# A change to a kernel

A Trainium2 kernel in raw Bass. Each change is traced through the code before it is run; then its result is given, and at the end why.

## The inputs

From the reference program:

~~~python
kernel_name = 'mk_early_fusion_d1_tok_img512_r4_7e329e'
~~~

The reference program's inputs, by name, type and shape:

~~~text
x: float32 [8, 1, 128, 128]
txt: float32 [8, 128, 128]
L0_tok_W1_w: float32 [128, 256]
L0_tok_W1_b: float32 [128]
L0_tok_W1_sw: float32 [128, 256]
L0_tok_W1_sb: float32 [128]
L0_tok_W2_w: float32 [128, 256]
L0_tok_W2_b: float32 [128]
L0_tok_W2_sw: float32 [128, 256]
L0_tok_W2_sb: float32 [128]
L0_tok_W3_w: float32 [128, 128]
L0_tok_W3_b: float32 [128]
L0_tok_eps_in1: float32 [256]
L0_tok_eps_out1: float32 [128]
L0_tok_eps_in2: float32 [256]
L0_tok_eps_out2: float32 [128]
L0_attn_Wq: float32 [128, 256]
L0_attn_bq: float32 [256]
L0_attn_Wk: float32 [128, 256]
L0_attn_bk: float32 [256]
L0_attn_Wv: float32 [128, 128]
L0_attn_bv: float32 [128]
L0_ffn_gate_w: float32 [8, 128]
L0_ffn_w1: float32 [8, 512, 128]
L0_ffn_w2: float32 [8, 128, 512]
L0_ffn_w3: float32 [8, 512, 128]
L0_ffn_sw1: float32 [512, 128]
L0_ffn_sw2: float32 [128, 512]
~~~

## The kernel

This version passes the check below. Parts that the changes do not touch are left out, as marked.

~~~python
import math
import numpy as np
import concourse.bass as bass
from concourse import mybir
from contextlib import ExitStack
B, IMG_SIDE, PATCH = 8, 128, 16
SIDE = IMG_SIDE // PATCH
N_IMG, N_TXT = SIDE * SIDE, 128
SEQ = N_IMG + N_TXT
D = 128
T = B * SEQ // 128
PAIRS = B // 2
TJ = 3
PT = TJ * 128
HEADS, DH = 8, 16
HS = 2 * HEADS
HSC = 8
LAM = 0.5
KC = PATCH * PATCH // 128
E, I = 8, 512
IC = I // 128
SLOT_TILES = (B * SEQ + E * 127) // 128
EPS = 1e-5
NPART = 3
K_PARTS = (0, 1, 2, 0, 1, 0)
Q_PARTS = (0, 0, 0, 1, 1, 2)
SROWS = 16 * len(K_PARTS)
SHALF = SEQ - 128
# ... lines 29 to 40 left out
def build_kernel(nc, xT, txt, wn, npack, rows, wpack, cpack, w13, w2, out):
# ... lines 42 to 47 left out
    split_dram = nc.dram_tensor("split_scratch", [4 * PAIRS, NPART, 128, PT], BF16, kind="Internal").ap()
# ... lines 49 to 51 left out
    with ctx:
        def sb(name, shape, dt=F32):
            return ctx.enter_context(nc.sbuf_tensor(name, shape, dt))
        def sem(name):
            return ctx.enter_context(nc.semaphore(name))
        bank = [ctx.enter_context(nc.psum_tensor(f"bank{i}", [128, 512], F32)) for i in range(8)]
        NST = 3
# ... lines 59 to 74 left out
        def C(name):
            return c_sb[:, CC[name]]
        def N(name):
            return np_sb[:, NC_[name]]
        ident = C("ident")
# ... lines 80 to 86 left out
        bq4 = sb("bq4", [128, 2])
# ... lines 88 to 102 left out
        NF = 4
        f_ring = sb("f_ring", [128, NF, PT])
        r1, r1v = sb("r1", [128, PT]), sb("r1v", [128, PT])
        parts = sb("parts", [128, NF, NPART, PT], BF16)
# ... lines 107 to 115 stand in the diff
        rs = sb("rs", [128, TJ, HS])
        o1 = sb("o1", [128, TJ, HS, DH])
        o2 = sb("o2", [128, TJ * D])
        lg = sb("lg", [128, T, E])
        mxl = sb("mxl", [128, T])
        oh = sb("oh", [128, T, E])
# ... lines 122 to 127 stand in the diff
        incl = sb("incl", [128, E])
        base = sb("base", [128, E])
        one8 = sb("one8", [128, E])
# ... lines 131 to 136 left out
        spaces = {"stack": [words, 0], "exp": [p_ring[:, :, :, :, :].rearrange("p a g s q -> p (a g s q)"), 0]}
# ... lines 138 to 146 left out
        xs = carve("exp", NX, XW)
        xsT = carve("exp", 2, D)
# ... lines 149 to 156 left out
        ld_x, ld_wn, ld_rows, ld_wp, ld_c, ld_txt, ld_np = [sem(f"ld_{n}") for n in ("x", "wn", "rows", "wp", "c", "txt", "np")]
        ld_exp = sem("ld_exp")
        dve_step, pool_step, act_step = sem("dve_step"), sem("pool_step"), sem("act_step")
        noise_done, diag_done, eo_mm = sem("noise_done"), sem("diag_done"), sem("eo_mm")
        noisy = sem("noisy")
        tok_mm = sem("tok_mm")
        gm_done = sem("gm_done")
        ex_done = sem("ex_done")
        act_done = sem("act_done")
        h_mm = sem("h_mm")
        hn_ready = sem("hn_ready")
        tr_done = sem("tr_done")
        hnT_done = sem("hnT_done")
        bq_done = sem("bq_done")
        misc_ready = sem("misc_ready")
        out_read = sem("out_read")
        f_done = sem("f_done")
        hi_done = sem("hi_done")
        split_done = [sem(f"split_done{i}") for i in range(NF)]
        split_wr = [sem(f"split_wr{i}") for i in range(NF)]
        stack_ld = [[sem(f"stack_ld{i}{c}") for c in range(2)] for i in range(NST)]
        max_ld = [[sem(f"max_ld{i}{c}") for c in range(2)] for i in range(NST)]
        init_done = sem("init_done")
# ... lines 180 to 186 stand in the diff
        zero_done, xs_zeroed, scattered = sem("zero_done"), sem("xs_zeroed"), sem("scattered")
        sh_mm, sh_act, sh_y, sh_add = [sem(n) for n in ("sh_mm", "sh_act", "sh_y", "sh_add")]
        xs_ld = [sem(f"xs_ld{i}") for i in range(NX)]
        x_tr, x_cp, up_a, up_b, silu_done, gated, g_tr, g_cp, y_mm, y_cp = [sem(n) for n in (
            "x_tr", "x_cp", "up_a", "up_b", "silu_done", "gated", "g_tr", "g_cp", "y_mm", "y_cp")]
# ... lines 192 to 205 stand in the diff
        UP_BANKS, GT_BANK, XT_BANK, Y_BANKS, RANK_BANK = ((2, 3), (6, 7)), 1, 4, (5, 0), 4
        def mbank(item):
            return bank[6 + misc_no[item] % 2]
        def evacuated(item):
            kind, p, n = item
            if kind == "proj":
                return (f_done, 4 * p + n + 1) if n < 4 else (v_done, p + 1)
            return (mx_evac, 2 * p + n + 1) if kind == "max" else (out_read, TJ * p + n + 1)
        def batches(j):
            return {0: [(0, 128, 0)], 1: [(0, SHALF, 0), (SHALF, 128 - SHALF, 1)], 2: [(0, 128, 1)]}[j]
        block = ctx.enter_context(nc.Block())
        @block.sync
        def _(sp):
            sp.dma_start(np_sb[:, :], npack).then_inc(ld_np, 16)
            sp.dma_start(c_sb[:, :], cpack).then_inc(ld_c, 16)
            sp.dma_start(wn_sb, wn).then_inc(ld_wn, 16)
            sp.dma_start(x_sb, xT).then_inc(ld_x, 16)
            sp.dma_start(rows_sb[:, :, :], rows.to_broadcast([128, 2, 128])).then_inc(ld_rows, 16)
            sp.dma_start(wp_sb[:, :], wpack).then_inc(ld_wp, 16)
            for b in range(B):
                p, odd = divmod(b, 2)
                if odd:
                    sp.dma_start(h[:, TJ * p + 2, :], txt[b, :, :]).then_inc(ld_txt, 16)
                else:
                    sp.dma_start(h[N_IMG:128, TJ * p, :], txt[b, 0:128 - N_IMG, :]).then_inc(ld_txt, 16)
                    sp.dma_start(h[0:SHALF, TJ * p + 1, :], txt[b, 128 - N_IMG:128, :]).then_inc(ld_txt, 16)
            def store_parts(r):
# ... lines 233 to 274 stand in the diff
                sp.dma_start(w13_sb[:, e, :, :], w13[e, :, :, :]).then_inc(ld_exp, 16)
                sp.dma_start(w2_sb[:, e, :, :], w2[e, :, :, :]).then_inc(ld_exp, 16)
            def load_xs(t):
                if t >= NX:
                    sp.wait_ge(x_tr, t - NX + 1)
                    sp.wait_ge(id_done, t - NX + 1)
                sp.dma_start(xs[:, t % NX, :], xs_dram[128 * t:128 * (t + 1), :]).then_inc(xs_ld[t % NX], 16)
            base_v = base_dram.rearrange("(t p) d -> p t d", p=128)
            for tc in range(2):
                sp.wait_ge(sh_add, tc + 1)
                sp.dma_start(base_v[:, 4 * tc:4 * tc + 4, :], h[:, 4 * tc:4 * tc + 4, :]).then_inc(base_st, 16)
            sp.wait_ge(scattered, 16 * T)
            for t in range(NX):
                load_xs(t)
            sp.wait_ge(sh_add, 3)
            sp.dma_start(base_v[:, 8:12, :], h[:, 8:12, :]).then_inc(base_st, 16)
# ... lines 291 to 293 left out
        def _(pool):
            steps = [0]
            def link(ins):
                steps[0] += 1
                ins.then_inc(pool_step, 1)
                pool.wait_ge(pool_step, steps[0])
# ... lines 300 to 302 left out
            def ones_rows(b):
                if b == NST - 1:
                    pool.wait_ge(h_mm, 2)
                pool.memset(k_st[b][SROWS:SROWS + NPART, :, :], 1.0).then_inc(ones_done, 1)
                pool.wait_ge(ones_done, b + 1)
            def split(r):
                pool.wait_ge(f_done, r + 1)
                pool.wait_ge(hi_done, r + 1)
                f, pr = f_ring[:, r % NF, :], parts[:, r % NF, :, :]
                link(pool.tensor_tensor(r1[:, :], f, pr[:, 0, :], ALU.subtract))
# ... lines 313 to 339 stand in the diff
                pool.indirect_dma_start(out=xs_dram, out_offset=bass.IndirectOffsetOnAxis(ap=slot_u[:, t:t + 1], axis=0),
                                        in_=hn[:, t, :], in_offset=None).then_inc(scattered, 16)
            def index(t):
                return bass.IndirectOffsetOnAxis(ap=id_u[:, t:t + 1], axis=0)
            def gather_base(t):
# ... lines 345 to 350 left out
                pool.indirect_dma_start(out=y_base[:, t % NY, :], out_offset=None, in_=base_dram, in_offset=index(t),
                                        bounds_check=B * SEQ - 1, oob_is_err=False).then_inc(based[t % NY], 16)
            gather_base(0)
            gather_base(1)
            for t in range(SLOT_TILES):
                pool.wait_ge(y_cp, t + 1)
                pool.indirect_dma_start(out=out, out_offset=index(t), in_=y_sb[:, t % NY, :], in_offset=None,
                                        bounds_check=B * SEQ - 1, oob_is_err=False).then_inc(stored[t % NY], 16)
# ... lines 359 to 363 left out
        def _(act):
            for half in range(2):
                act.wait_ge(gm_done, half + 1)
                c = slice(HALF_TOK * half, HALF_TOK * (half + 1))
                act.activation(ex[:, c], gm[:, c], ACT.Exp).then_inc(ex_done, 1)
            def copy_hnT(n):
# ... lines 370 to 414 stand in the diff
            evac_max(0, 1)
# ... lines 416 to 435 stand in the diff
            copy_hnT(PAIRS + 2)
            def gelu(k):
                act.wait_ge(sh_mm, k + 1)
# ... lines 439 to 441 left out
                act.activation(a_sh[:, tc % 2, ic, :], bank[SH_BANKS[k % 4]][:, :], ACT.Gelu).then_inc(sh_act, 1)
            for k in range(4):
                gelu(k)
            copy_hnT(PAIRS + 3)
            for k in range(4, 3 * IC):
                gelu(k)
            def silu(t):
# ... lines 449 to 451 left out
                act.activation(sA[:, t % 2, :], bank[UP_BANKS[0][t % 2]][:, :], ACT.Silu).then_inc(silu_done, 1)
            def copy_gT(t):
# ... lines 454 to 456 left out
                act.activation(gT[:, t % 2, :], bank[GT_BANK][:, :], ACT.Copy).then_inc(g_cp, 1)
# ... lines 458 to 463 left out
        def _(dve):
            steps = [0]
            def link(ins):
                steps[0] += 1
                ins.then_inc(dve_step, 1)
                dve.wait_ge(dve_step, steps[0])
# ... lines 470 to 482 left out
            dve.wait_ge(ld_c, 16)
            for m in range(2):
                dve.tensor_scalar(diag[:, m, :], ident, noise[:, 4 + m:5 + m], None, ALU.mult).then_inc(diag_done, 1)
            dve.wait_ge(ld_wn, 16)
            dve.wait_ge(eo_mm, 1)
            for m, wdst in enumerate((w1n, w2n)):
# ... lines 489 to 492 left out
                dve.tensor_tensor(wdst[:, :, :], wt[:, :, :], wn_sb[:, 2 * m, :, :], ALU.add).then_inc(noisy, 1)
# ... lines 494 to 497 left out
            dve.tensor_scalar(bq4[:, :], N("bq"), DH ** -0.5, None, ALU.mult).then_inc(bq_done, 1)
# ... lines 499 to 502 left out
            for half in range(2):
                c = slice(HALF_TOK * half, HALF_TOK * (half + 1))
                dve.wait_ge(tok_mm, 2 * half + 1)
                dve.tensor_scalar(gm[:, c], bank[3 * half][:, 0:HALF_TOK], bn_[:, 0:1], 20.0, ALU.add, ALU.min).then_inc(gm_done, 1)
            def mish(half):
# ... lines 508 to 513 left out
                link(dve.tensor_scalar(mr[:, c], mu[:, c], 2.0, None, ALU.add))
                link(dve.reciprocal(ex[:, c], mr[:, c]))
                link(dve.tensor_tensor(mu[:, c], mu[:, c], ex[:, c], ALU.mult))
                dve.tensor_tensor(g_sb[:, c], mu[:, c], inner[:, c], ALU.mult).then_inc(act_done, 1)
            hv = h[:, :, :].rearrange("p (a j) d -> p a j d", j=TJ)
            def image_tokens(half):
                dve.wait_ge(h_mm, half + 1)
                n = PAIRS // 2
                for odd in range(2):
                    q = slice(64 * odd, 64 * odd + 64)
                    pb = peb[q, :].rearrange("p (a d) -> p a d", a=1).to_broadcast([64, n, D])
                    link(dve.tensor_tensor(hv[q, n * half:n * (half + 1), odd, :], bank[2 + 3 * half][q, 0:n * D].rearrange("p (a d) -> p a d", a=n), pb, ALU.add))
# ... lines 526 to 532 left out
            def ln_scale(t0, t1):
                link(dve.tensor_scalar(ve[:, t0:t1], mv[:, t0:t1, 1], EPS, None, ALU.add))
                rsqrt(rstd[:, t0:t1], ve[:, t0:t1], ln_u[:, t0:t1])
# ... lines 536 to 578 stand in the diff
                o2v = o2[:, :].rearrange("p (a x) -> p a x", a=2 * TJ)
                link(dve.tensor_tensor(o2v, ov[:, :, 0, :], ov[:, :, 1, :], ALU.add))
                link(dve.tensor_tensor(hp, hp, o2v, ALU.add))
                ln_stats(TJ * p, TJ * (p + 1))
            mish(0)
            image_tokens(0)
            dve.wait_ge(ld_txt, 16 * 3 * PAIRS)
# ... lines 586 to 617 stand in the diff
            link(dve.tensor_reduce(mxl[:, :], lg[:, :, :], AX.X, ALU.max))
            def wide(ap):
                return ap.rearrange("p (t a) -> p t a", a=1).to_broadcast([128, T, E])
            def over_tiles(ap):
                return ap.rearrange("p (a e) -> p a e", a=1).to_broadcast([128, T, E])
            link(dve.tensor_tensor(oh[:, :, :], lg[:, :, :], wide(mxl[:, :]), ALU.is_ge))
            link(dve.tensor_tensor(oh[:, :, :], oh[:, :, :], over_tiles(C("prio")), ALU.mult))
# ... lines 625 to 628 left out
            link(dve.tensor_reduce(cnt[:, :], bank[RANK_BANK][:, 256:256 + T * E].rearrange("p (t e) -> p e t", e=E), AX.X, ALU.add))
            link(dve.tensor_scalar(cnt[:, :], cnt[:, :], 127.0, None, ALU.add))
# ... lines 631 to 633 left out
            link(dve.tensor_tensor_scan(incl[:, :], one8[:, :], tiles_e[:, :], 0.0, ALU.mult, ALU.add))
            link(dve.tensor_tensor(base[:, :], incl[:, :], tiles_e[:, :], ALU.subtract))
            link(dve.tensor_scalar(base[:, :], base[:, :], 128.0, None, ALU.mult))
            link(dve.tensor_tensor(lg[:, :, :], bank[RANK_BANK][:, 128:128 + T * E].rearrange("p (t e) -> p t e", e=E), over_tiles(base[:, :]), ALU.add))
            link(dve.tensor_tensor(lg[:, :, :], lg[:, :, :], oh[:, :, :], ALU.mult))
            link(dve.tensor_reduce(slot_f[:, :], lg[:, :, :], AX.X, ALU.add))
# ... lines 640 to 646 left out
            for tc in range(3):
                dve.wait_ge(sh_y, tc + 1)
                hv4 = h[:, 4 * tc:4 * tc + 4, :].rearrange("p t d -> p (t d)")
                dve.tensor_tensor(hv4, bank[SY_BANKS[tc]][:, :], hv4, ALU.add).then_inc(sh_add, 1)
            def take_x(t):
# ... lines 652 to 656 left out
                dve.tensor_copy(xsT[:, t % 2, :], bank[XT_BANK][:, 0:D]).then_inc(x_cp, 1)
            def gate(t):
# ... lines 659 to 662 left out
                dve.tensor_tensor(gate_sb[:, t % 2, :], bank[UP_BANKS[1][t % 2]][:, :], sA[:, t % 2, :], ALU.mult).then_inc(gated, 1)
            def add_base(t):
# ... lines 665 to 668 left out
                dve.tensor_tensor(y_sb[:, t % NY, :], bank[Y_BANKS[t % 2]][:, 0:D], y_base[:, t % NY, :], ALU.add).then_inc(y_cp, 1)
# ... lines 670 to 678 left out
        def _(pe):
            pe.wait_ge(ld_c, 16)
# ... lines 681 to 685 left out
            for half in range(2):
                for m, wsrc in enumerate((w1n, w2n)):
                    pe.wait_ge(noisy, m + 1)
                    for kc in range(KC):
                        ins = pe.matmul(bank[3 * half + m][:, 0:HALF_TOK], wsrc[:, kc, :], x_sb[:, kc, HALF_TOK * half:HALF_TOK * (half + 1)],
                                        start=(kc == 0), stop=(kc == KC - 1))
                    ins.then_inc(tok_mm, 1)
            def image_tokens(half):
                pe.wait_ge(act_done, half + 1)
                pe.wait_ge(ld_wp, 16)
                for b in range(B // 2):
                    p, odd = divmod(b, 2)
                    at = HALF_TOK * half + N_IMG * b
                    ins = pe.matmul(bank[2 + 3 * half][64 * odd:64 * odd + 64, D * p:D * (p + 1)], g_sb[:, at:at + N_IMG], W("w3"), start=True, stop=True)
                ins.then_inc(h_mm, 1)
            def transposes(n):
                pe.wait_ge(hn_ready, TJ * (n + 1))
                if n >= 2:
                    pe.wait_ge(hnT_done, n - 1)
                if n >= PAIRS and n < PAIRS + 2:
                    pe.wait_ge(s_max, TJ * HEADS * PAIRS)
                for i in range(TJ):
                    ins = pe.transpose(bank[n % 2][:, 128 * i:128 * (i + 1)], hn[:, TJ * (n % PAIRS) + i, 0:D], ident)
                ins.then_inc(tr_done, 1)
            image_tokens(0)
            def wait_bank(item):
# ... lines 712 to 727 stand in the diff
            def score(p, hd, j):
                g = TJ * (HEADS * p + hd) + j
# ... lines 730 to 736 stand in the diff
                    for r0, rn, bb in batches(j):
                        ins = pe.matmul(bank[g % 2][r0:r0 + rn, SEQ * s:SEQ * (s + 1)],
                                        q_st[p % NST][0:SROWS, 2 * hd + s, 128 * j + r0:128 * j + r0 + rn],
                                        k_st[p % NST][0:SROWS, 2 * hd + s, SEQ * bb:SEQ * (bb + 1)], start=True, stop=True)
# ... lines 741 to 757 stand in the diff
                    for r0, rn, bb in batches(j):
                        ins = pe.matmul(bank[2 + g % 2][r0:r0 + rn, SEQ * s:SEQ * (s + 1)],
# ... lines 760 to 792 stand in the diff
            for g in range(TJ * HEADS):
                if g == GH + 3:
                    max_rows(0, 0)
                score(0, g // TJ, g % TJ)
            max_rows(0, 1)
            for p in range(PAIRS):
                nxt = [(p + 1, a // TJ, a % TJ) for a in range(TJ * HEADS)] if p + 1 < PAIRS else []
                for hd in range(HEADS):
                    half = 2 * p + hd // 4
                    ahead = nxt[4 * hd:4 * hd + 4]
                    for j in range(TJ):
# ... lines 804 to 826 stand in the diff
                    ins = pe.matmul(bank[RANK_BANK][:, E * t:E * (t + 1)], hnT[:, 128 * t:128 * (t + 1)], W("gate"), start=True, stop=True)
                if t1 == T:
                    ins.then_inc(lg_mm, 1)
            def sh_hidden(k):
                tc, ic = divmod(k, IC)
                pe.wait_ge(hnT_done, PAIRS + (4 * tc + 3) // TJ + 1)
                if k >= 4:
                    pe.wait_ge(sh_act, k - 3)
                elif k < 2:
                    pe.wait_ge(exp_done, TJ * HEADS * PAIRS)
                else:
                    pe.wait_ge(out_read, TJ * PAIRS)
                pe.matmul(bank[SH_BANKS[k % 4]][:, :], W("sw1")[:, 128 * ic:128 * (ic + 1)], hnT[:, 512 * tc:512 * (tc + 1)], start=True, stop=True)\
                    .then_inc(sh_mm, 1)
            def sh_out(tc):
                pe.wait_ge(sh_act, IC * (tc + 1))
                if tc == 0:
                    pe.wait_ge(av_free[1], 2 * PAIRS)
                if tc >= 2:
                    pe.wait_ge(sh_add, tc - 1)
                for i in range(4):
                    for ic in range(IC):
# ... lines 849 to 864 stand in the diff
            pe.matmul(rank, tri_b[:, :], ohv, start=True, stop=False)
# ... lines 866 to 872 stand in the diff
            def turn_x(t):
                pe.wait_ge(xs_ld[t % NX], 16 * (t // NX + 1))
                if t >= 1:
# ... lines 876 to 878 left out
                pe.transpose(bank[XT_BANK][:, 0:D], xs[:, t % NX, 0:D], ident).then_inc(x_tr, 1)
            def up(t, e, m):
# ... lines 881 to 885 left out
                pe.matmul(bank[UP_BANKS[m][t % 2]][:, :], xsT[:, t % 2, :], w13_sb[:, bass.ds(e, 1), m, :].rearrange("p a i -> p (a i)"), start=True, stop=True)\
                    .then_inc(up_b if m else up_a, 1)
            def turn_g(t):
# ... lines 889 to 891 left out
                for c in range(IC):
                    ins = pe.transpose(bank[GT_BANK][:, 128 * c:128 * (c + 1)], gate_sb[:, t % 2, 128 * c:128 * (c + 1)], ident)
# ... lines 894 to 911 left out
            for t in range(SLOT_TILES):
# ... lines 913 to 916 left out
                nxt = expert_of(t + 1) if t + 1 < SLOT_TILES else None
# ... lines 918 to 965 left out
~~~

## The check

Each version is built for the chip and then run in the instruction-level simulator with its race detector on. The run must end, and the outputs must be finite and agree with the reference within bounds. A version can fail by a data race, a semaphore race, a deadlock, NaN or inf, wrong values, a read of memory that it has not written, or a refusal by the build. The simulator fills memory that was never written with NaN and refuses most reads of bytes that still belong to an earlier tile.

## Change 1, to the kernel above

~~~diff
--- before.py
+++ after.py
@@ -107,9 +107,9 @@
         q_st, k_st = [[stacks[:, (2 * i + m) * 2 * SF:(2 * i + m + 1) * 2 * SF].rearrange("p (g t) -> p g t", g=HS) for i in range(NST)] for m in range(2)]
         vaug = sb("vaug", [128, T, HEADS, 32])
         smax = sb("smax", [128, 2, TJ, HS])
-        mx_f = sb("mx_f", [HSC, PT])
-        mx_r = sb("mx_r", [HSC, PT])
-        mx_p = sb("mx_p", [HSC, 2, NPART, PT], BF16)
+        mx_r = sb("mx_r", [128, TJ, HSC])
+        mx_s = sb("mx_s", [128, 2, TJ, NPART, HSC], BF16)
+        mx_p = sb("mx_p", [NPART * HSC, 2, PT], BF16)
         GH = TJ * HEADS // 2
         p_ring = sb("p_ring", [128, 2, GH, 2, SEQ])
         oT = sb("oT", [128, 2, 2, PT])
@@ -122,6 +122,7 @@
         oh_b = sb("oh_b", [128, T, E], BF16)
         tri_b = sb("tri_b", [128, 128], BF16)
         ones_b = sb("ones_b", [128, 128], BF16)
+        ident_b = sb("ident_b", [128, 128], BF16)
         cnt = sb("cnt", [128, E])
         cnt_i = sb("cnt_i", [128, E], I32)
         tiles_e = sb("tiles_e", [128, E])
@@ -180,7 +181,7 @@
         ones_done = sem("ones_done")
         v_done = sem("v_done")
         s_ready, s_max = sem("s_ready"), sem("s_max")
-        mx_evac, mx_hi, mx_split = sem("mx_evac"), sem("mx_hi"), sem("mx_split")
+        mx_evac, mx_split = sem("mx_evac"), sem("mx_split")
         st_ready, exp_done = sem("st_ready"), sem("exp_done")
         av_done, av_free = sem("av_done"), [sem("av_free0"), sem("av_free1")]
         lg_mm, oh_done, rank_mm, slot_done, et_done = [sem(n) for n in ("lg_mm", "oh_done", "rank_mm", "slot_done", "et_done")]
@@ -192,14 +193,16 @@
         id_done, base_clear, base_st = sem("id_done"), sem("base_clear"), sem("base_st")
         based = [sem(f"based{i}") for i in range(NY)]
         stored = [sem(f"stored{i}") for i in range(NY)]
+        INIT = 6
         def proj_items(p):
             return [("proj", p, n) for n in range(5)]
         misc_order = proj_items(0) + proj_items(1) + [("max", 0, 0), ("max", 0, 1)]
         for p in range(PAIRS):
             misc_order += proj_items(p + 2) if p + 2 < PAIRS else []
             misc_order += [("max", p + 1, 0)] if p + 1 < PAIRS else []
-            misc_order += [("out", p - 1, j) for j in range(TJ)] if p >= 1 else []
+            misc_order += [("out", p - 1, 0)] if p >= 1 else []
             misc_order += [("max", p + 1, 1)] if p + 1 < PAIRS else []
+            misc_order += [("out", p - 1, j) for j in range(1, TJ)] if p >= 1 else []
         misc_order += [("out", PAIRS - 1, j) for j in range(TJ)]
         misc_no = {item: n for n, item in enumerate(misc_order)}
         SH_BANKS, SY_BANKS = (2, 3, 6, 7), (5, 0, 5)
@@ -233,42 +236,41 @@
                 sp.wait_ge(split_done[r % NF], r // NF + 1)
                 sp.dma_start(split_dram[r, :, :, :].rearrange("s x t -> x s t"), parts[:, r % NF, :, :])\
                     .then_inc(split_wr[r % NF], 16)
-            def load_stacks(p):
+            def load_stacks(p, ch):
                 b = p % NST
                 if p >= NST:
                     sp.wait_ge(st_ready, TJ * HEADS * (p - NST + 1))
-                for n in range(4):
-                    r, ch = 4 * p + n, n // 2
-                    if n % 2 == 0:
-                        st, blocks = q_st[b], [(j, 1, s) for j, s in enumerate(Q_PARTS)]
-                    else:
-                        st, blocks = k_st[b], [(0, 3, 0), (3, 2, 0), (5, 1, 0)]
+                for m, st, blocks in ((0, q_st[b], ((0, 3, 0, 1), (3, 2, 1, 1), (5, 1, 2, 1))), (1, k_st[b], ((0, 1, 0, 3), (3, 1, 0, 2), (5, 1, 0, 1)))):
+                    r = 4 * p + 2 * ch + m
                     sp.wait_ge(split_wr[r % NF], 16 * (r // NF + 1))
-                    src = split_dram[r, :, :, :].rearrange("s (d g) t -> (s d) (g t)", g=HSC)
-                    for j, m, s in blocks:
-                        sp.dma_start(st[16 * j:16 * (j + m), HSC * ch:HSC * (ch + 1), :].rearrange("p g t -> p (g t)"),
-                                     src[16 * s:16 * (s + m), :]).then_inc(stack_ld[b][ch], 16)
+                    src = split_dram[r, :, :, :].rearrange("s (d g) t -> s d (g t)", g=HSC)
+                    for j, copies, s, n in blocks:
+                        dst = st[16 * j:16 * (j + copies * n), HSC * ch:HSC * (ch + 1), :].rearrange("p g t -> p (g t)")
+                        part = src[s:s + 1, :, :].to_broadcast([copies, 16, HSC * PT]) if m == 0 else \
+                            src[s:s + n, :, :].rearrange("s d x -> (s d) x")
+                        sp.dma_start(dst, part).then_inc(stack_ld[b][ch], 16)
             def load_max(p, ch):
                 b = p % NST
-                sp.wait_ge(mx_split, 2 * p + ch + 1)
+                sp.wait_ge(mx_evac, 2 * p + ch + 1)
                 for s in range(NPART):
-                    sp.dma_start(q_st[b][SROWS + s:SROWS + s + 1, HSC * ch:HSC * (ch + 1), :], mx_p[:, ch, s, :])\
+                    sp.dma_start(q_st[b][SROWS + s:SROWS + s + 1, HSC * ch:HSC * (ch + 1), :], mx_p[HSC * s:HSC * (s + 1), ch, :])\
                         .then_inc(max_ld[b][ch], 16)
-            for p in range(2):
-                for n in range(4):
+            def send(p, ch):
+                for n in (2 * ch, 2 * ch + 1):
                     store_parts(4 * p + n)
-                load_stacks(p)
+                load_stacks(p, ch)
             for ch in range(2):
+                send(0, ch)
+            for ch in range(2):
+                send(1, ch)
                 load_max(0, ch)
             sp.wait_ge(zero_done, 1)
             for t in range(SLOT_TILES):
                 sp.dma_start(xs_dram[128 * t:128 * (t + 1), :], empty[:, :]).then_inc(xs_zeroed, 16)
             for p in range(1, PAIRS):
-                if p + 1 < PAIRS:
-                    for n in range(4):
-                        store_parts(4 * (p + 1) + n)
-                    load_stacks(p + 1)
                 for ch in range(2):
+                    if p + 1 < PAIRS:
+                        send(p + 1, ch)
                     load_max(p, ch)
             sp.wait_ge(st_ready, TJ * HEADS * (PAIRS - 1))
             for e in range(E):
@@ -313,27 +315,21 @@
                 link(pool.tensor_scalar(pr[:, 1, :], r1[:, :], 1.0, 0.0, ALU.mult, ALU.add))
                 pool.tensor_tensor(pr[:, 2, :], r1[:, :], pr[:, 1, :], ALU.subtract).then_inc(split_done[r % NF], 1)
                 pool.wait_ge(split_done[r % NF], r // NF + 1)
-            def split_max(p, ch):
-                pool.wait_ge(mx_evac, 2 * p + ch + 1)
-                pool.wait_ge(mx_hi, 2 * p + ch + 1)
-                mp = mx_p[:, ch, :, :]
-                link(pool.tensor_tensor(mx_r[:, :], mx_f[:, :], mp[:, 0, :], ALU.subtract))
-                link(pool.tensor_scalar(mp[:, 1, :], mx_r[:, :], 1.0, 0.0, ALU.mult, ALU.add))
-                pool.tensor_tensor(mp[:, 2, :], mx_r[:, :], mp[:, 1, :], ALU.subtract).then_inc(mx_split, 1)
-                pool.wait_ge(mx_split, 2 * p + ch + 1)
             ones_rows(0)
             ones_rows(1)
-            for r in (0, 2, 4, 5, 6, 7):
+            pool.memset(vaug[:, :, :, DH:DH + 1], 1.0).then_inc(init_done, 1)
+            pool.memset(vaug[:, :, :, DH + 1:32], 0.0).then_inc(init_done, 1)
+            pool.memset(one8[:, :], 1.0).then_inc(init_done, 1)
+            pool.wait_ge(ld_c, 16)
+            for dst, name in ((ident_b, "ident"), (tri_b, "tri"), (ones_b, "ones")):
+                pool.tensor_copy(dst[:, :], C(name)).then_inc(init_done, 1)
+            pool.wait_ge(init_done, INIT)
+            for r in range(16):
+                if r in (1, 3):
+                    continue
                 split(r)
-            ones_rows(2)
-            for ch in range(2):
-                split_max(0, ch)
-            for p in range(1, PAIRS):
-                if p + 1 < PAIRS:
-                    for n in range(4):
-                        split(4 * (p + 1) + n)
-                for ch in range(2):
-                    split_max(p, ch)
+                if r == 7:
+                    ones_rows(2)
             pool.wait_ge(slot_done, 1)
             pool.wait_ge(xs_zeroed, 16 * SLOT_TILES)
             for t in range(T):
@@ -370,45 +366,43 @@
                 act.wait_ge(tr_done, n + 1)
                 c = PT * (n % PAIRS)
                 act.activation(hnT[:, c:c + PT], bank[n % 2][:, 0:PT], ACT.Copy).then_inc(hnT_done, 1)
-            def evac_proj(p):
-                for n in range(4):
-                    r = 4 * p + n
-                    item = ("proj", p, n)
-                    act.wait_ge(misc_ready, misc_no[item] + 1)
-                    if r >= NF:
-                        act.wait_ge(split_done[r % NF], r // NF)
-                    bias = N("bk")[:, n // 2:n // 2 + 1] if n % 2 else bq4[:, n // 2:n // 2 + 1]
-                    act.activation(f_ring[:, r % NF, :], mbank(item)[:, 0:PT], ACT.Identity, bias=bias,
-                                   scale=1.0 if n % 2 else DH ** -0.5).then_inc(f_done, 1)
+            def evac_proj(p, n):
+                r = 4 * p + n
+                item = ("proj", p, n)
+                act.wait_ge(misc_ready, misc_no[item] + 1)
+                if r >= NF:
+                    act.wait_ge(split_done[r % NF], r // NF)
+                    act.wait_ge(split_wr[r % NF], 16 * (r // NF))
+                bias = N("bk")[:, n // 2:n // 2 + 1] if n % 2 else bq4[:, n // 2:n // 2 + 1]
+                for dst, done in ((parts[:, r % NF, 0, :], hi_done), (f_ring[:, r % NF, :], f_done)):
+                    act.activation(dst, mbank(item)[:, 0:PT], ACT.Identity, bias=bias, scale=1.0 if n % 2 else DH ** -0.5).then_inc(done, 1)
             def evac_max(p, ch):
                 item = ("max", p, ch)
                 act.wait_ge(misc_ready, misc_no[item] + 1)
                 if p >= 1:
                     act.wait_ge(max_ld[(p - 1) % NST][ch], 16 * NPART * ((p - 1) // NST + 1))
-                if p + ch >= 1:
-                    act.wait_ge(mx_split, 2 * p + ch)
-                act.activation(mx_f[:, :], mbank(item)[0:HSC, 0:PT], ACT.Copy).then_inc(mx_evac, 1)
-                act.wait_ge(mx_evac, 2 * p + ch + 1)
-                act.activation(mx_p[:, ch, 0, :], mx_f[:, :], ACT.Copy).then_inc(mx_hi, 1)
+                act.activation(mx_p[:, ch, :], mbank(item)[0:NPART * HSC, 0:PT], ACT.Copy).then_inc(mx_evac, 1)
             def exp(p, hd, j):
                 g = TJ * (HEADS * p + hd) + j
                 act.wait_ge(st_ready, g + 1)
                 half = g // GH
                 if half >= 2:
-                    act.wait_ge(av_done, 4 * (half - 1))
+                    act.wait_ge(av_done, 8 * (half - 1))
                 act.activation(p_ring[:, half % 2, g % GH, :, :], bank[2 + g % 2][:, 0:2 * SEQ].rearrange("p (s q) -> p s q", s=2),
                                ACT.Exp).then_inc(exp_done, 1)
             def evac_av(half, bb):
-                act.wait_ge(av_done, 4 * half + 2 * (bb + 1))
+                act.wait_ge(av_done, 8 * half + 4 * (bb + 1))
                 if half >= 2 and half % 2 == 0 and bb == 0:
                     act.wait_ge(misc_ready, misc_no[("out", half // 2 - 1, TJ - 1)] + 1)
                 act.activation(oT[:, half % 2, :, SEQ * bb:SEQ * (bb + 1)],
                                bank[4 + bb][:, 0:2 * SEQ].rearrange("p (s q) -> p s q", s=2), ACT.Copy).then_inc(av_free[bb], 1)
             copy_hnT(0)
             act.wait_ge(bq_done, 1)
-            evac_proj(0)
+            for n in range(4):
+                evac_proj(0, n)
             copy_hnT(1)
-            evac_proj(1)
+            for n in range(4):
+                evac_proj(1, n)
             copy_hnT(2)
             copy_hnT(3)
             evac_max(0, 0)
@@ -416,20 +410,21 @@
             for p in range(PAIRS):
                 for hd in range(HEADS):
                     half = 2 * p + hd // 4
-                    for j in range(TJ):
-                        exp(p, hd, j)
+                    exp(p, hd, 0)
+                    if hd in (1, 2) and p + 2 < PAIRS:
+                        evac_proj(p + 2, 2 * hd - 1)
+                    exp(p, hd, 1)
+                    exp(p, hd, 2)
+                    if hd in (0, 1) and p + 2 < PAIRS:
+                        evac_proj(p + 2, 2 * hd)
                     if hd % 4 == 0 and half >= 2:
                         evac_av(half - 2, 1)
-                    if hd % 4 == 2 and half >= 1:
+                    if hd in (3, 6) and p + 1 < PAIRS:
+                        evac_max(p + 1, hd // 6)
+                    if hd in (2, 7) and half >= 1:
                         evac_av(half - 1, 0)
-                    if hd == 2 and p + 2 < PAIRS:
-                        evac_proj(p + 2)
-                    if hd == 3 and p + 1 < PAIRS:
-                        evac_max(p + 1, 0)
-                    if hd == 6 and p + 1 < PAIRS:
-                        evac_max(p + 1, 1)
-                    if hd in (5, 6) and p == PAIRS - 1:
-                        copy_hnT(PAIRS + hd - 5)
+                    if hd in (2, 3) and p == PAIRS - 1:
+                        copy_hnT(PAIRS + hd - 2)
             evac_av(2 * PAIRS - 2, 1)
             evac_av(2 * PAIRS - 1, 0)
             evac_av(2 * PAIRS - 1, 1)
@@ -536,43 +531,48 @@
                 for t in range(t0, t1):
                     dve.tensor_scalar(hn[:, t, 0:D], h[:, t, :], mv[:, t, 0:1], rstd[:, t:t + 1], ALU.subtract, ALU.mult)\
                         .then_inc(hn_ready, 1)
-            def high_part(p):
-                for n in range(4):
-                    r = 4 * p + n
-                    f, pr = f_ring[:, r % NF, :], parts[:, r % NF, :, :]
-                    dve.wait_ge(f_done, r + 1)
-                    if r >= NF:
-                        dve.wait_ge(split_wr[r % NF], 16 * (r // NF))
-                    dve.tensor_copy(pr[:, 0, :], f).then_inc(hi_done, 1)
-                    if r in (1, 3):
-                        dve.wait_ge(hi_done, r + 1)
-                        link(dve.tensor_tensor(r1v[:, :], f, pr[:, 0, :], ALU.subtract))
-                        link(dve.tensor_copy(pr[:, 1, :], r1v[:, :]))
-                        dve.tensor_tensor(pr[:, 2, :], r1v[:, :], pr[:, 1, :], ALU.subtract).then_inc(split_done[r % NF], 1)
+            def split(r):
+                f, pr = f_ring[:, r % NF, :], parts[:, r % NF, :, :]
+                dve.wait_ge(hi_done, r + 1)
+                dve.wait_ge(f_done, r + 1)
+                link(dve.tensor_tensor(r1v[:, :], f, pr[:, 0, :], ALU.subtract))
+                link(dve.tensor_copy(pr[:, 1, :], r1v[:, :]))
+                dve.tensor_tensor(pr[:, 2, :], r1v[:, :], pr[:, 1, :], ALU.subtract).then_inc(split_done[r % NF], 1)
+                dve.wait_ge(split_done[r % NF], 1)
+            def take_v(p):
                 item = ("proj", p, 4)
                 dve.wait_ge(misc_ready, misc_no[item] + 1)
                 bv = rows_sb[:, 1:2, :].rearrange("p a (h d) -> p a h d", d=DH).to_broadcast([128, TJ, HEADS, DH])
-                for j in range(TJ):
-                    ins = dve.tensor_tensor(vaug[:, TJ * p + j, :, 0:DH], mbank(item)[:, 128 * j:128 * (j + 1)].rearrange("p (h d) -> p h d", d=DH),
-                                            bv[:, j, :, :], ALU.add)
-                ins.then_inc(v_done, 1)
+                dve.tensor_tensor(vaug[:, TJ * p:TJ * (p + 1), :, 0:DH], mbank(item)[:, 0:PT].rearrange("p (j h d) -> p j h d", j=TJ, d=DH),
+                                  bv, ALU.add).then_inc(v_done, 1)
             def row_max(p, hd, j):
                 g = TJ * (HEADS * p + hd) + j
                 dve.wait_ge(s_ready, g + 1)
                 if p >= 2 and g % (TJ * HEADS) == 0:
-                    dve.wait_ge(misc_ready, misc_no[("max", p - 2, 1)] + 1)
+                    dve.wait_ge(mx_split, 2 * (p - 1))
                 dve.tensor_reduce(smax[:, p % 2, j, 2 * hd:2 * hd + 2], bank[g % 2][:, 0:2 * SEQ].rearrange("p (s k) -> p s k", s=2),
                                   AX.X, ALU.max, negate=True).then_inc(s_max, 1)
-            def attn_out(p):
-                for j in range(TJ):
-                    item = ("out", p, j)
-                    dve.wait_ge(misc_ready, misc_no[item] + 1)
-                    v = mbank(item)[:, :].rearrange("p (a c) -> p a c", c=32)
-                    link(dve.reciprocal(rs[:, j, :], v[:, :, DH]))
-                    rv = rs[:, j, :].rearrange("p (a s b) -> p a s b", s=2, b=4)
-                    link(dve.tensor_scalar(rv[:, :, 1, :], rv[:, :, 1, :], -LAM, None, ALU.mult))
-                    dve.tensor_tensor(o1[:, j, :, :], v[:, :, 0:DH], rs[:, j, :].rearrange("p (a c) -> p a c", c=1).to_broadcast([128, HS, DH]), ALU.mult)\
-                        .then_inc(out_read, 1)
+            def split_max(p, ch):
+                dve.wait_ge(s_max, TJ * HEADS * p + GH * (ch + 1))
+                if p >= 1:
+                    dve.wait_ge(misc_ready, misc_no[("max", p - 1, ch)] + 1)
+                if p + ch >= 1:
+                    dve.wait_ge(mx_split, 2 * p + ch)
+                src = smax[:, p % 2, :, HSC * ch:HSC * (ch + 1)]
+                link(dve.tensor_copy(mx_s[:, ch, :, 0, :], src))
+                link(dve.tensor_tensor(mx_r[:, :, :], src, mx_s[:, ch, :, 0, :], ALU.subtract))
+                link(dve.tensor_copy(mx_s[:, ch, :, 1, :], mx_r[:, :, :]))
+                dve.tensor_tensor(mx_s[:, ch, :, 2, :], mx_r[:, :, :], mx_s[:, ch, :, 1, :], ALU.subtract).then_inc(mx_split, 1)
+            def out_tile(p, j):
+                item = ("out", p, j)
+                dve.wait_ge(misc_ready, misc_no[item] + 1)
+                v = mbank(item)[:, :].rearrange("p (a c) -> p a c", c=32)
+                link(dve.reciprocal(rs[:, j, :], v[:, :, DH]))
+                rv = rs[:, j, :].rearrange("p (a s b) -> p a s b", s=2, b=4)
+                link(dve.tensor_scalar(rv[:, :, 1, :], rv[:, :, 1, :], -LAM, None, ALU.mult))
+                dve.tensor_tensor(o1[:, j, :, :], v[:, :, 0:DH], rs[:, j, :].rearrange("p (a c) -> p a c", c=1).to_broadcast([128, HS, DH]), ALU.mult)\
+                    .then_inc(out_read, 1)
+            def out_join(p):
                 dve.wait_ge(out_read, TJ * (p + 1))
                 ov = o1[:, :, :, :].rearrange("p j (a s b) d -> p (j a) s (b d)", s=2, b=4)
                 hp = h[:, TJ * p:TJ * (p + 1), :].rearrange("p j (a x) -> p (j a) x", a=2)
@@ -586,32 +586,36 @@
             ln_stats(0, 6)
             ln_scale(0, 6)
             mish(1)
-            high_part(0)
+            split(1)
+            split(3)
+            take_v(0)
             image_tokens(1)
             ln_stats(6, 12)
             ln_scale(6, 12)
-            high_part(1)
-            dve.tensor_copy(tri_b[:, :], C("tri"))
-            dve.tensor_copy(ones_b[:, :], C("ones"))
-            dve.memset(one8[:, :], 1.0)
-            dve.memset(vaug[:, :, :, DH:DH + 1], 1.0)
-            dve.memset(vaug[:, :, :, DH + 1:32], 0.0).then_inc(init_done, 1)
-            for hd in range(HEADS):
-                for j in range(TJ):
-                    row_max(0, hd, j)
+            take_v(1)
+            for a in range(TJ * HEADS):
+                row_max(0, a // TJ, a % TJ)
+                if (a + 1) % GH == 0:
+                    split_max(0, a // GH)
             for p in range(PAIRS):
                 nxt = [(p + 1, a // TJ, a % TJ) for a in range(TJ * HEADS)] if p + 1 < PAIRS else []
                 for hd in range(HEADS):
                     for g in nxt[4 * hd:4 * hd + 4]:
                         row_max(*g)
+                    if hd in (2, 5) and nxt:
+                        split_max(p + 1, hd // 5)
                     if hd == 2 and p + 2 < PAIRS:
-                        high_part(p + 2)
-                    if hd == 5 and p == PAIRS - 1:
+                        take_v(p + 2)
+                    if hd == 0 and p == PAIRS - 1:
                         ln_scale(0, 6)
-                    if hd == 5 and p >= 1:
-                        attn_out(p - 1)
+                    if hd >= 5 and p >= 1:
+                        out_tile(p - 1, hd - 5)
+                if p >= 1:
+                    out_join(p - 1)
             ln_scale(6, 9)
-            attn_out(PAIRS - 1)
+            for j in range(TJ):
+                out_tile(PAIRS - 1, j)
+            out_join(PAIRS - 1)
             ln_scale(9, 12)
             dve.wait_ge(lg_mm, 1)
             link(dve.tensor_copy(lg[:, :, :], bank[RANK_BANK][:, 0:T * E].rearrange("p (t e) -> p t e", e=E)))
@@ -712,16 +716,15 @@
                 n = misc_no[item]
                 if n >= 2:
                     pe.wait_ge(*evacuated(misc_order[n - 2]))
-            def proj(p):
+            def proj(p, n):
                 tok = slice(PT * p, PT * (p + 1))
                 pe.wait_ge(hnT_done, p + 1)
-                for n in range(4):
-                    item = ("proj", p, n)
-                    wait_bank(item)
+                item = ("proj", p, n)
+                wait_bank(item)
+                if n < 4:
                     w = W("wk" if n % 2 else "wq")[:, 128 * (n // 2):128 * (n // 2) + 128]
                     pe.matmul(mbank(item)[:, 0:PT], w, hnT[:, tok], start=True, stop=True).then_inc(misc_ready, 1)
-                item = ("proj", p, 4)
-                wait_bank(item)
+                    return
                 for j in range(TJ):
                     ins = pe.matmul(mbank(item)[:, 128 * j:128 * (j + 1)], hnT[:, PT * p + 128 * j:PT * p + 128 * (j + 1)], W("wv"), start=True, stop=True)
                 ins.then_inc(misc_ready, 1)
@@ -730,7 +733,7 @@
                 if g == 0:
                     pe.wait_ge(hnT_done, PAIRS)
                 if g % GH == 0:
-                    pe.wait_ge(stack_ld[p % NST][hd // 4], 16 * 9 * (p // NST + 1))
+                    pe.wait_ge(stack_ld[p % NST][hd // 4], 16 * 6 * (p // NST + 1))
                 if g >= 2:
                     pe.wait_ge(s_max, g - 1)
                 for s in range(2):
@@ -741,17 +744,18 @@
                 ins.then_inc(s_ready, 1)
             def max_rows(p, ch):
                 item = ("max", p, ch)
-                pe.wait_ge(s_max, TJ * HEADS * p + GH * (ch + 1))
+                pe.wait_ge(init_done, INIT)
+                pe.wait_ge(mx_split, 2 * p + ch + 1)
                 wait_bank(item)
                 for j in range(TJ):
-                    ins = pe.transpose(mbank(item)[0:HSC, 128 * j:128 * (j + 1)], smax[:, p % 2, j, HSC * ch:HSC * (ch + 1)], ident)
+                    ins = pe.matmul(mbank(item)[0:NPART * HSC, 128 * j:128 * (j + 1)], mx_s[:, ch, j, :, :].rearrange("p s g -> p (s g)"), ident_b[:, :],
+                                    start=True, stop=True)
                 ins.then_inc(misc_ready, 1)
             def score_t(p, hd, j):
                 g = TJ * (HEADS * p + hd) + j
                 if g % GH == 0:
                     pe.wait_ge(max_ld[p % NST][hd // 4], 16 * NPART * (p // NST + 1))
                     pe.wait_ge(ones_done, NST)
-                    pe.wait_ge(init_done, 1)
                 if g >= 2:
                     pe.wait_ge(exp_done, g - 1)
                 for s in range(2):
@@ -760,33 +764,35 @@
                                         k_st[p % NST][0:SROWS + NPART, 2 * hd + s, 128 * j + r0:128 * j + r0 + rn],
                                         q_st[p % NST][0:SROWS + NPART, 2 * hd + s, SEQ * bb:SEQ * (bb + 1)], start=True, stop=True)
                 ins.then_inc(st_ready, 1)
-            def weigh(half, c):
-                bb, j, r0, rn = ((0, 0, 0, 128), (0, 1, 0, SHALF), (1, 1, SHALF, 128 - SHALF), (1, 2, 0, 128))[c]
+            def weigh(half, u):
+                bb, s, i = u // 4, u // 2 % 2, u % 2
+                j, r0, rn = (((0, 0, 128), (1, 0, SHALF)), ((1, SHALF, 128 - SHALF), (2, 0, 128)))[bb][i]
                 p, hg = divmod(half, 2)
-                if c == 0:
+                if u == 0:
                     pe.wait_ge(exp_done, GH * (half + 1))
-                if c % 2 == 0 and half >= 1:
+                    pe.wait_ge(v_done, p + 1)
+                if u % 4 == 0 and half >= 1:
                     pe.wait_ge(av_free[bb], half)
                 for a in range(4):
-                    ins = pe.matmul(bank[4 + bb][32 * a:32 * a + 32, 0:2 * SEQ], vaug[r0:r0 + rn, TJ * p + j, 4 * hg + a, :],
-                                    p_ring[r0:r0 + rn, half % 2, TJ * a + j, :, :].rearrange("p s q -> p (s q)"),
-                                    start=(c % 2 == 0), stop=(c % 2 == 1))
+                    ins = pe.matmul(bank[4 + bb][32 * a:32 * a + 32, SEQ * s:SEQ * (s + 1)], vaug[r0:r0 + rn, TJ * p + j, 4 * hg + a, :],
+                                    p_ring[r0:r0 + rn, half % 2, TJ * a + j, s, :], start=(i == 0), stop=(i == 1))
                 ins.then_inc(av_done, 1)
-            def out_rows(p):
+            def out_rows(p, j):
                 for bb in range(2):
                     pe.wait_ge(av_free[bb], 2 * (p + 1))
-                for j in range(TJ):
-                    item = ("out", p, j)
-                    wait_bank(item)
-                    for hg in range(2):
-                        for s in range(2):
-                            c = 128 * (2 * hg + s)
-                            ins = pe.transpose(mbank(item)[:, c:c + 128], oT[:, hg, s, 128 * j:128 * (j + 1)], ident)
-                    ins.then_inc(misc_ready, 1)
+                item = ("out", p, j)
+                wait_bank(item)
+                for hg in range(2):
+                    for s in range(2):
+                        c = 128 * (2 * hg + s)
+                        ins = pe.transpose(mbank(item)[:, c:c + 128], oT[:, hg, s, 128 * j:128 * (j + 1)], ident)
+                ins.then_inc(misc_ready, 1)
             transposes(0)
-            proj(0)
+            for n in range(5):
+                proj(0, n)
             transposes(1)
-            proj(1)
+            for n in range(5):
+                proj(1, n)
             image_tokens(1)
             transposes(2)
             transposes(3)
@@ -804,23 +810,25 @@
                         if ahead:
                             score(*ahead[j])
                         score_t(p, hd, j)
+                        if j == 1:
+                            if hd < 3 and p + 2 < PAIRS:
+                                proj(p + 2, 2 * hd)
+                            if hd in (3, 6) and nxt:
+                                max_rows(p + 1, hd // 6)
+                            if hd == 7 and p >= 1:
+                                out_rows(p - 1, 2)
+                            if hd in (1, 2) and p == PAIRS - 1:
+                                transposes(PAIRS + hd - 1)
+                        elif half >= 1:
+                            weigh(half - 1, 2 * (hd % 4) + j // 2)
                     if ahead:
                         score(*ahead[3])
-                    if half >= 1:
-                        weigh(half - 1, hd % 4)
-                    if hd == 2 and p + 2 < PAIRS:
-                        proj(p + 2)
-                    if hd == 3 and nxt:
-                        max_rows(p + 1, 0)
-                    if hd == 5 and p >= 1:
-                        out_rows(p - 1)
-                    if hd == 6 and nxt:
-                        max_rows(p + 1, 1)
-                    if hd in (5, 6) and p == PAIRS - 1:
-                        transposes(PAIRS + hd - 5)
-            for c in range(4):
-                weigh(2 * PAIRS - 1, c)
-            transposes(PAIRS + 2)
+                    if hd < 2 and p + 2 < PAIRS:
+                        proj(p + 2, 2 * hd + 1)
+                    if hd in (5, 6) and p >= 1:
+                        out_rows(p - 1, hd - 5)
+            for u in range(8):
+                weigh(2 * PAIRS - 1, u)
             def logits(t0, t1):
                 pe.wait_ge(hnT_done, PAIRS + (t1 - 1) // TJ + 1)
                 for t in range(t0, t1):
@@ -849,16 +857,16 @@
                         ins = pe.matmul(bank[SY_BANKS[tc]][:, 128 * i:128 * (i + 1)], a_sh[:, tc % 2, ic, 128 * i:128 * (i + 1)],
                                         W("sw2")[:, D * ic:D * (ic + 1)], start=(ic == 0), stop=(ic == IC - 1))
                 ins.then_inc(sh_y, 1)
-            sh_hidden(0)
-            sh_hidden(1)
-            pe.wait_ge(av_free[0], 2 * PAIRS)
+            for j in range(TJ):
+                out_rows(PAIRS - 1, j)
+            transposes(PAIRS + 2)
             logits(0, 9)
-            out_rows(PAIRS - 1)
-            for k in range(2, 8):
+            for k in range(4):
                 sh_hidden(k)
             transposes(PAIRS + 3)
             logits(9, T)
-            sh_out(0)
+            sh_hidden(4)
+            sh_hidden(5)
             pe.wait_ge(oh_done, 1)
             rank = bank[RANK_BANK][:, 128:128 + T * E]
             ohv = oh_b[:, :, :].rearrange("p t e -> p (t e)")
@@ -866,7 +874,8 @@
             for u in range(1, T):
                 pe.matmul(rank[:, E * u:T * E], ones_b[:, :], ohv[:, 0:E * (T - u)], start=False, stop=(u == T - 1))
             pe.matmul(bank[RANK_BANK][:, 256:256 + T * E], ones_b[:, :], ohv, start=True, stop=True).then_inc(rank_mm, 1)
-            for k in range(8, 12):
+            sh_out(0)
+            for k in range(6, 12):
                 sh_hidden(k)
             sh_out(1)
             sh_out(2)
~~~

### Trace

1. Hunks in the diff's order.
 - Buffers: `mx_f` goes. `mx_r` becomes [128,3,8], `mx_s` [128,2,3,3,8] bf16 is new, `mx_p` becomes [24,2,384] bf16, `ident_b` is new.
 - Semaphores: `mx_hi` goes. `INIT = 6`. `misc_order` moves ("out",p-1,1..2) behind ("max",p+1,1).
 - SP: `load_stacks(p, ch)` uses six DMAs, one kind with a broadcast source. `send` replaces four stores, and `load_max` waits `mx_evac`.
 - Pool: `split_max` goes, initial memsets and bf16 copies arrive, and `ones_rows(2)` follows r=7.
 - ACT: `evac_proj(p,n)` writes both `parts[..,0,:]` and `f_ring`; `evac_max` writes once; av counts go from 4 to 8; the loop is reordered.
 - DVE: `split` for r=1,3, `take_v`, `split_max`, `out_tile`, `out_join`.
 - PE: `proj(p,n)`, `max_rows` as a matmul, `weigh` in 8 units, `out_rows(p,j)`, a reordered tail.

2. Space. Removed per partition: 1536+1536+4608 = 7680 B. Added: 96+288+1536+256 = 2176 B. The kernel shrinks.

3. Stack contents. `Q_PARTS=(0,0,0,1,1,2)`. The q blocks (0,3,0,1), (3,2,1,1), (5,1,2,1) put part 0 in rows 0-47, part 1 in 48-79, part 2 in 80-95. The k blocks take s 0..2 into rows 0-47, 0..1 into 48-79, 0 into 80-95, which is `K_PARTS`. With x=(d g), d=16, g=8, the merge "(s d)" has strides 128·PT and 8·PT, and 16·8 = 128, so it is one step. r = 4p+2ch+m keeps even n for q. Six DMAs match `16 * 6 * (p // NST + 1)`.

4. Is the broadcast DMA legal? The destination is `st[0:48]` flattened to [48,3072]; the source is [3,16,3072] with a step of 0. The counts agree, 147456 each, in the same order. The Trainium skill's DMA page lets a source repeat, and the destination steps partitions only in dim 0. The ranks differ; `load_max` already pairs [1,8,384] with [8,384], which is a milder mismatch. Whether the builder takes 3x16 against 48 is not shown, so this stays a small residue.

5. Do stack loads start too early? Formerly r=4..7 hung on DVE `hi_done`, after DVE `image_tokens(1)`; now ACT gives `hi_done`. So chunk 0 of q_st[1] and k_st[1] can be loaded before PE `image_tokens(1)`. The carve lines for "stack" are left out. `ones_rows(0)` and `ones_rows(1)` write k_st[0] and k_st[1] at once, with no wait, and q_st[1] lies between them in `stacks`. Only b=2 waits `h_mm` 2. So the printed lines point to b=2 alone. Its loads come in `send(2,·)`, after `load_max(0,·)`, hence after scores, `hnT_done` 4 and `h_mm` 2.

6. The parts ring. For r=4, ACT waits `split_done[0]>=1` and `split_wr[0]>=16` before writing slot 0, so old readers and the store have finished. r=5 waits on DVE's `split(1)`; r=12 waits `split_wr[0]>=48`. Pool waits both `f_done` and `hi_done`. `f_done` is on the second read of the bank and ACT is strict FIFO, so `evacuated` covers both reads. Whether ACT rounds `hi` just as a copy of f would does not matter: the remainder f-hi is split in turn.

7. Row maxima. DVE for p=0: after a=11 `split_max(0,0)` waits `s_max` 12; after a=23 ch 1 waits 24. In the loop hd=2 closes rows 0-11 and hd=5 rows 12-23. `mx_s[:,ch]` is rewritten after `misc_ready` of ("max",p-1,ch), so the matmul has read it. `smax` slot p%2 is rewritten after `mx_split >= 2*(p-1)`: for p=2 that is 2, both chunks of p=0. `mx_r` reuse waits the previous `mx_split`.
 The matmul has a [128,24] bf16 stationary operand and `ident_b` moving, giving 24 rows in (s g) order; `mx_p[8s:8s+8]` is part s. All values are bf16, so the identity product is exact. The three `start=True` column groups are disjoint and complete.

8. First reads of the Pool-made constants. Three memsets plus three copies give `INIT` = 6. `max_rows` waits 6 before `ident_b`; `weigh`, `tri_b` and `ones_b` come later on PE, and DVE reads `one8` after `lg_mm`. `take_v` writes columns 0:DH, the memsets DH:32, so they are disjoint. Its operands have three free dims at most and one PSUM input.

9. Misc banks and order. PE for p: proj n=0 (hd0 j1), 1 (hd0 end), 2, 3, 4 (hd2 j1), max0 (hd3 j1), out0 (hd5 end), max1 (hd6 j1), out1 (hd6 end), out2 (hd7 j1). `misc_order` reads the same.
 ACT takes n=0 after exp(0,2), n=1 after exp(1,0), n=2 after exp(1,2), n=3 after exp(2,0). Does PE ever wait ahead of ACT? proj 2 needs n=0: those exps have their `st_ready`. proj 3 needs n=1, after exp(1,0): issued. max0 needs n=3: issued. out1 needs out0, DVE hd5; out2 needs max1, ACT hd6. Next p: proj 0 needs out1, proj 1 needs out2. No cycle.

10. SP queue. `send(0,0)`, `send(0,1)`, `send(1,0)`, `load_max(0,0)`, `send(1,1)`. `load_max(0,0)` needs `mx_evac` 1, which needs scores of p=0, whose stacks both chunks have been sent; ACT's r=6,7 need stores 2,3, also sent. `send(3,0)` waits `st_ready` 24 before b=0 is reused, and `score(3,0,0)` comes at p=2. This drains.

11. `weigh`. u=0,1: bank 4, s=0, rows 0-127 then 0-63; u=2,3 the same for s=1; u=4..7 bank 5. Would the start at u=2 harm s=0? The PSUM page says `first_mm` clears bits, not data, and s=0 ended at u=1. hd%4 and j in (0,2) give u=0..7 once each. Counts: 8 per half, so `evac_av` waits 8·half+4 or +8 and `exp` 8·(half-1). First: half 2 waits 8, made during half 1. Last: `weigh(7,4)` waits `av_free[1]` 7, from `evac_av(6,1)`. `evac_av(2p,0)` at hd7 waits out(p-1,2), which PE issued at hd7 j1; so `oT` is free and nothing loops.

12. Tail. Removed `pe.wait_ge(av_free[0], 2 * PAIRS)`: `out_rows(3,0)` now stands first and waits both at 8, so bank 4 is free for `logits`. `ln_scale(0,6)` at p=3 hd0 follows `out_join(1)` at the end of p=2; `transposes(4)`, `(5)` need `hn_ready` 15, 18 and `s_max` 96. `transposes(6)` needs 21 from `ln_scale(6,9)` after `out_join(2)`. `sh_hidden(2)` waits `out_read` 12. `copy_hnT(7)` follows gelu 3, and PE has issued hidden 0..3. `sh_out(0)` precedes hidden 8, so a gelu waiting for `sh_y` (unseen line) can be met; `sh_out(2)` waits `sh_add` 1, reached after `rank_mm`.

13. Weighing. No count, bank or slot failed. The riskiest new access is the earlier load of q_st[1] under ACT's `hi_done`, likely closed, since of the `ones_rows` only b=2 waits `h_mm` 2. The broadcast source of the q loads is the remaining doubt, as a build refusal. The forecast is a pass.

Verdict before the run: it passes the check (chance of passing: 82 in 100).

### Result

The version passed the check.

## Why change 1 passed

A near version deadlocked:

~~~text
DeadlockException: Deadlock detected!
simulate(): machine quiescent with 45 timeline(s) still parked — deadlock:
  core 0 I-1615: parked on SemWait { wait: SyncWait { sync_type: semaphore, id: 124, ant_name: Some("misc_ready"), wait_mode: sem_ge_imm, wait_value: Some(29), wait_reg: None }, receive_overhead_ns: 7 }
  core 0 I-209: parked on SemWait { wait: SyncWait { sync_type: semaphore, id: 153, ant_name: Some("mx_evac"), wait_mode: sem_ge_imm, wait_value: Some(6), wait_reg: None }, receive_overhead_ns: 0 }
[cut]
~~~

From that version to this one:

~~~diff
--- before.py
+++ after.py
@@ -420,8 +420,8 @@
                     if hd % 4 == 0 and half >= 2:
                         evac_av(half - 2, 1)
-                    if hd % 4 == 2 and half >= 1:
-                        evac_av(half - 1, 0)
                     if hd in (3, 6) and p + 1 < PAIRS:
                         evac_max(p + 1, hd // 6)
+                    if hd in (2, 7) and half >= 1:
+                        evac_av(half - 1, 0)
                     if hd in (2, 3) and p == PAIRS - 1:
                         copy_hnT(PAIRS + hd - 2)
~~~

The easiest place to break is the three-way order of `evac_max`, `evac_av` and `out_rows` around hd 6 and 7.

`evac_av(2p, 0)` for p >= 1 waits for `misc_ready` of `("out", p - 1, TJ - 1)`. PE issues that item at hd 7, j 1, after `wait_bank`, which requires the item two places earlier to be evacuated. For p = 1 and 2 that is `("max", p + 1, 1)`, which ACT evacuates at hd 6; for p = 3 it is `("out", 2, 0)`, which DVE evacuates at hd 5.

In this version `evac_max(p + 1, 1)` comes at hd 6. `evac_av(2p, 0)` comes at hd 7, behind `exp(p, 7, 2)`, whose scores PE issues after `out_rows(p - 1, 2)`. The wait is therefore met.

The near version used `hd % 4 == 2`, so `evac_av` ran at hd 6, ahead of `evac_max`. For p = 1, `("out", 0, 2)` is number 28 in `misc_order`, so ACT waits for `misc_ready` 29, the value in the message. Item 26 is `("max", 2, 1)`, whose evacuation is `mx_evac` 6, the other value. I-1615 is that ACT wait or DVE's `out_tile(0, 2)`, which waits for the same value. I-209 is likely PE's `wait_bank` or SP's `load_max(2, 1)`, which waits for the same value; the message names no engine.

The rule comes from the code: ACT takes its work in order, so a wait must not precede the work that its signal needs. The earlier kernel issued all of `out_rows(p - 1)` at hd 5, before that wait.

The trace in hindsight. The forecast was right. Steps 9 and 11 decided it: step 9 places max1 at hd 6 and out2 at hd 7, and step 11 notes that `evac_av(2p,0)` waits for out(p-1,2) only after PE issued it. Those are the lines that the near version gets wrong. One line of step 9 is false, without effect on its conclusion: "Next p: proj 0 needs out1, proj 1 needs out2" never occurs, since `out` items start at p = 1 and `proj` items end there. The proj items 0 and 1 of p = 1 need `("max", 1, 0)` and `("max", 1, 1)`, and after p = 1 it is `("max", 3, 0)` that needs out1 and `("out", 1, 0)` that needs out2. The bytes (7680 and 2176), the `hn_ready` counts 15, 18 and 21, the `av_free` counts and the stack rows all recount. Step 5 inferred the overlay, whose lines are left out, from the printed `ones_rows` lines, and step 12 leaned on an unseen gelu line. The result settles step 4's doubt: the build accepts the broadcast source against a [48, 3072] destination, and the values agree in the simulator. Behaviour on a chip was not run.

To carry over. When evacuations of shared PSUM banks are reordered on one in-order engine, number the bank items and check that no wait for a later item stands ahead of the evacuation that this item's bank needs. Here that meant following `misc_order` two places back from `("out", p - 1, TJ - 1)`.
